# A change to a kernel

A Trainium2 kernel in raw Bass. Each change is traced through the code before it is run; then its result is given, and at the end why.

## The inputs

The reference program's inputs, by name, type and shape:

~~~text
x: float32 [4, 1024, 256]
ctx_768: float32 [4, 77, 192]
mask_BxS2_bk0: bool [4, 77]
L0_xattn_ln_x_g: float32 [192]
L0_xattn_ln_x_b: float32 [192]
L0_xattn_ln_l_g: float32 [256]
L0_xattn_ln_l_b: float32 [256]
L0_xattn_qn_g: float32 [64]
L0_xattn_kn_g: float32 [64]
L0_xattn_Wq: float32 [256, 256]
L0_xattn_Wkv: float32 [512, 192]
L0_xattn_Wlkv: float32 [512, 256]
L0_xattn_Wo: float32 [256, 256]
L0_xattn_bo: float32 [256]
L0_ffn_gate_w: float32 [64, 256]
L0_ffn_gate_bias: float32 [64]
L0_ffn_w_gate: float32 [64, 256, 128]
L0_ffn_w_up: float32 [64, 256, 128]
L0_ffn_w_down: float32 [64, 128, 256]
~~~

## The kernel

This version passes the check below. Parts that the changes do not touch are left out, as marked.

~~~python
from contextlib import ExitStack
import numpy as np
import concourse.bass as bass
from concourse import mybir
F32 = mybir.dt.float32
F32R = mybir.dt.float32r
BF16 = mybir.dt.bfloat16
U32 = mybir.dt.uint32
I32 = mybir.dt.int32
U8 = mybir.dt.uint8
ALU = mybir.AluOpType
ACT = mybir.ActivationFunctionType
AX = mybir.AxisListType
P = 128
B, S, D = 4, 1024, 256
NCTX, DCTX = 77, 192
H, DH = 4, 64
PR = H // 2
TPB = S // P
QT = 4
QW = QT * P
NKT = TPB + 1
# ... lines 23 to 29 stand in the diff
I = 128
ROUTE_SCALE = 2.5
# ... lines 32 to 38 left out
SIDE = 3
RING = 8
PLANES = 3
# ... lines 42 to 48 stand in the diff
BY_QUERIES = ((B - 1, 1),)
def key_order(b):
    return (0, 1, 2, 3, 4, 5, 6, 7, TPB) if b == 0 else (4, 5, 6, 7, 0, 1, 2, 3, TPB)
COST = {"z": {"act": 0.6}, "ln_turn": {"pe": 0.25, "act": 0.95}, "qk": {"pe": 1.3, "act": 1.2}, "split": {"pool": 1.3},
# ... lines 53 to 56 left out
        "qb": {"pe": 0.9, "act": 1.2}, "residual": {"pool": 3.2}, "proj": {"pe": 0.9, "dve": 1.1}, "store": {},
        "hn_scale": {"dve": 0.7}, "hn": {"act": 0.6}, "hn_turn": {"pe": 0.25, "act": 0.4},
        "logits": {"pe": 0.45, "act": 0.25}, "gates": {"dve": 0.9}, "group_sums": {"dve": 2.2}, "groups": {"dve": 0.9},
# ... lines 60 to 67 stand in the diff
          "count", "pos", "slots", "slot_ids", "weights", "scale_weights")
CHOICE_TIME = {"gates": 0.9, "group_sums": 2.2, "groups": 0.85, "mask_groups": 1.4, "bar_groups": 0.45,
               "best": 0.75, "replace": 1.2, "chosen": 0.45, "count": 0.9, "pos": 0.9, "slots": 1.4, "slot_ids": 0.4,
               "weights": 1.2, "scale_weights": 0.65}
# ... lines 72 to 78 stand in the diff
PHASE = 2 * NKT * PR
KEY_PACE = 4
# ... lines 81 to 85 left out
class Plan:
    def __init__(self):
        self.tasks, self.steps, self.blocks = [], [], []
        self.slots, self.load, self.at, self.newest, self.last_scatter = {}, {}, {}, {}, 0
        order = [(b, x, pr) for b in range(B) for x in range(2) for pr in range(PR)]
# ... lines 91 to 97 left out
        for n, blk in enumerate(order[1:]):
# ... lines 99 to 112 left out
        for x, q, at in LAST_ROUTES:
            rows_made = self.row_tasks(B - 1, x, q, q + 2)
            if q:
                last = rows_made.index(("hn", B - 1, x, QT - 1)) + 1
# ... lines 117 to 123 left out
        for g in range(n_slots):
            n, kt = g // 2, g // 2 % NKT
# ... lines 126 to 131 left out
            if g % 2 and kt == NKT - 1:
                self.add("o_copy", *order[n // NKT])
        for g in sorted(self.slots):
# ... lines 135 to 141 stand in the diff
                    B - 1, 1, q, q + 1):
                self.add(*t)
        self.schedule()
    def fill(self, g, cost):
        for e, c in cost.items():
            at = g
            while c > 0:
                have = self.load.get((e, at), 0.0)
                part = min(c, max(SLOT - have, 0.0))
# ... lines 151 to 153 left out
    def put(self, t, first, after=(), room=ROOM):
        first = max([first, self.newest.get(t[0], first)] + [self.at[k] + hop for k, hop in after])
# ... lines 156 to 164 left out
    def chain(self, tasks, first, after=(), pace=0):
        for n, t in enumerate(tasks):
            self.put(t, first + int(pace * n), after)
# ... lines 168 to 174 stand in the diff
    def keys(self, b, first, free, pace):
        begin = max(first, self.at[("stats", b, STATS_PIECES - 1)] + 1 if b else first)
# ... lines 177 to 201 left out
    def maxima(self, blk, first, due):
        b, x, pr = blk
        halves = (0, 1) if b == 0 else (1, 0)
        tasks = [("max", b, x, pr, t, half) for half in halves for t in range(QT)]
# ... lines 206 to 208 left out
        pace = max(due - 3 - first, 0) / len(tasks)
        after = [(("neg", *self.last_blk), 1)] if first > 0 else []
        for n, t in enumerate(tasks):
            made = [(("k_turn", b, QT * t[5] + QT - 1) if t[0] == "max" else ("mask_ctx", b), 1),
                    (("q_turn", b, QT * x + QT - 1), 1)]
            self.put(t, first + int(pace * n), after + made, 1)
        self.put(("neg", *blk), first, [(tasks[-1], 1), (tasks[-2], 1)], 0)
        self.put(("qb", *blk), first, [(("neg", *blk), 1), (("ql", b, KEY_PAIRS - 2), 1)], 0)
        self.last_blk = blk
    def route(self, half, first):
# ... lines 219 to 225 stand in the diff
                self.slots.setdefault(first + n // 4, []).append(t)
            first += len(tasks) // 4
        first = max(first, self.last_scatter)
        pace = 1.0 if half < (B - 2, 1) and x else 0.5
# ... lines 230 to 252 left out
    def route_tasks(self, b, x):
        out = [t for tiles in NORMED.get((b, x), ((0, QT),)) for t in self.row_tasks(b, x, *tiles)]
        last = out.index(("hn", b, x, QT - 1))
        out[last + 1:last + 1] = [("store", b, x), ("residual", b, 1) if x == 0 else ("residual", b + 1, 0)]
        for part in CHOSEN.get((b, x), ((0, QT),)):
# ... lines 258 to 261 left out
    def needs(self, t):
        kind = t[0]
# ... lines 264 to 267 left out
        if kind in ("z", "ln_turn", "split", "qk", "v", "q_turn", "k_turn"):
# ... lines 269 to 345 left out
        elif kind in ("max", "max_ctx"):
# ... lines 347 to 365 left out
            yield "sp", 0.2, [("store", c, y, "sp", 4.0)] + [("hn", c, y, q, "act") for q in range(QT)] if b + x else []
            yield "pool", 3.1, [(*t, "sp", 4.2 if b + x else 40.0)]
# ... lines 368 to 375 stand in the diff
            yield "sp", 0.2, [("proj", *t[1:], q, "dve") for q in range(QT)]
        elif kind == "hn_scale":
            b, x, piece, q0, q1 = t[1:]
            c, y = (b, 0) if x else (b - 1, 1)
            yield "dve", 0.65, [("proj", b, x, q, "dve") for q in range(q0, q1)] + (
# ... lines 381 to 395 left out
        elif kind in CHOICE:
# ... lines 397 to 399 left out
            done = [(CHOICE[n - 1], *t[1:], "dve")] if n else [("logits", b, x, q, "act") for q in range(q0, q1)]
# ... lines 401 to 404 left out
            if kind == "pos":
                yield "pe", 0.15 * (q1 - q0), done
                done = done + [(*t, "pe")]
# ... lines 408 to 416 left out
        elif kind == "scores":
            n = self.step_no[t[1:]]
            b, x, pr, kt = t[1:]
            done = []
# ... lines 421 to 424 left out
            if kt == 0:
                done.append(("qb", b, x, pr, "act"))
                if x == 0:
                    done.append(("kv_done", b, "sp", 4.5) if pr == 0 or not b else ("o_copy", b - 1, 1, 1, "sp", 4.5))
            yield "pe", 0.93, done
            done = [(*t, "pe", -0.46)]
            if n >= NPR:
                done.append(("values", *self.steps[n - NPR], "pe"))
# ... lines 433 to 455 stand in the diff
        if t == ("stats", 1, 0):
            return [("neg", 0, 0, 0, "dve")]
# ... lines 458 to 468 left out
    def schedule(self):
        tasks = self.tasks
        self.block_no = {k: n for n, k in enumerate(self.blocks)}
# ... lines 472 to 474 left out
        self.logits = [t for t in tasks if t[0] == "logits"]
# ... lines 476 to 479 left out
        for n, t in enumerate(tasks):
            parts = list(self.needs(t))
            for e, time, done in parts:
                done = done + self.behind(t, e)
                if e == "pe" and t[0] in UNITS:
                    done = done + [(*k, -time) for other, _, need in parts if other == UNITS[t[0]][1] for k in need
# ... lines 486 to 491 left out
        self.order = {e: [] for e in ENGINES}
        banks = [None] * SIDE
        filled = 0
        self.units = []
        def ready(e, n, t, time, done):
# ... lines 497 to 504 left out
            if e == "pe" and t[0] in UNITS:
                for i in range(UNITS[t[0]][0]):
                    last = banks[(filled + i) % SIDE]
# ... lines 508 to 537 left out
def build(nc, a, out):
    with ExitStack() as ctx:
        def sem(name):
            return ctx.enter_context(nc.semaphore(name))
# ... lines 542 to 548 stand in the diff
                 "slots_made", "rows_made", "scattered0", "scattered1",
                 *[f"w_early{n}" for n in range(3)], *[f"w_loaded{n}" for n in range(W_BUFS)],
# ... lines 551 to 554 left out
def rsqrt(v, link, x, shifted, y, t, pieces=range(4)):
# ... lines 556 to 563 left out
def layernorm_stats(v, link, s, m, b, piece):
    eps_v, scale, scale2, half, shifted = (m[n] for n in ("st_v", "ln_s", "st_r", "st_t", "st_i"))
    mean, var = m["mv"][:, :, 0], m["mv"][:, :, 1]
    lat = slice(0, TPB)
    if piece < 3:
# ... lines 569 to 571 left out
        for j in range(3 * piece, 3 * piece + 3):
            src = m["xin"][:, j, :] if j < TPB else m["xctx"][:]
            rj = P if j < TPB else NCTX
            i = v.bn_stats(m["bn"][0:rj, j, :], src)
        link(i)
    elif piece == 3:
        for j in range(NKT):
            rj = P if j < TPB else NCTX
# ... lines 580 to 597 left out
def program(nc, a, out, slot_rows, sums, s, ctx):
    def sb(name, shape, dt=F32):
        return ctx.enter_context(nc.sbuf_tensor(name, shape, dt))
    with ExitStack() as first:
        def sb_first(name, shape, dt=F32):
            return first.enter_context(nc.sbuf_tensor(name, shape, dt))
# ... lines 604 to 609 left out
        probs = sb_first("probs", [P, NPR, 2, QW])
        oT = sb_first("oT", [P, PR, QW])
# ... lines 612 to 633 left out
    ones = sb("ones_b", [P, P], BF16)
    slot_base = sb("slot_base", [P, E])
# ... lines 636 to 642 stand in the diff
    xin = pool_mem[:, x_at:raw_at].rearrange("p (t d) -> p t d", t=TPB)
    xctx = sb("xctx", [NCTX, DCTX])
# ... lines 645 to 678 left out
    ps_o = ctx.enter_context(nc.psum_tensor("ps_o", [P, 2, QW], F32))
    ps_u = ctx.enter_context(nc.psum_tensor("ps_u", [P, SIDE, 512], F32))
    m = locals()
    def parts(t, count, size):
        return [t[:, size * n:size * (n + 1)] for n in range(count)]
    w_at = parts(pool_2, 8, 3 * D) + parts(K0_2, 5, 3 * D) + parts(Q1a_2, 2, 3 * D) + parts(QL1a_2, 1, 3 * D)
    w_at += parts(Q0_2, 2, 3 * D) + parts(QL0_2, 1, 3 * D) + parts(sq_2, 1, 3 * D) + parts(st_2, 2, 3 * D)
    w_at += parts(K1_2, 5, 3 * D) + parts(Kb_2, 5, 3 * D) + parts(probs_2, 2, 3 * D) + parts(Q1b_2, 2, 3 * D)
    w_at += parts(qbT1_2, 1, 3 * D) + parts(wqkv_lo_2, 2, 3 * D)
# ... lines 688 to 694 stand in the diff
    sum_at = [parts(K1_2, 2, size) + parts(Q0_2, 1, size) + parts(Q1a_2, 1, size),
              parts(pool_2, 3, size) + parts(Kb_2, 1, size), parts(K0_2, 2, size) + parts(Kb_2, 2, size)[1:]
              + parts(Q1b_2, 1, size)]
# ... lines 698 to 701 left out
    units, steps, blocks = plan.units, plan.steps, plan.blocks
    unit_no = {u: i for i, u in enumerate(units)}
    step_no = {u: i for i, u in enumerate(steps)}
    block_no = {u: i for i, u in enumerate(blocks)}
# ... lines 706 to 720 left out
    def bank(u):
        return ps_u[:, unit_no[u] % SIDE, :]
    def wait_full(eng, u):
        eng.wait_ge(s["unit_full"], unit_no[u] + 1)
    def wait_empty(eng, u):
        eng.wait_ge(s["emptied_" + owner(u)], emptied[unit_no[u]])
    def wait_block(eng, blk):
        eng.wait_ge(s["values_done"], NKT * (block_no[blk] + 1))
    def rows_of(j):
        return P if j < TPB else NCTX
# ... lines 731 to 736 stand in the diff
        return raw[:, at % 2].rearrange("p c a (g e) d -> p (c a g) e d", e=2)
    def made(b, j, each=NKT, of=1):
# ... lines 739 to 755 left out
    with ExitStack() as inner, nc.Block() as block:
        inner.enter_context(nc.allow_non_contiguous_dma(reason="small constants"))
        @block.sync
        def _(sp):
            def fill_slots(half):
                mine = slice(half * E // 2, (half + 1) * E // 2)
                sp.dma_start(slot_rows.rearrange("(e p t) r -> p e (t r)", p=P, t=2)[:, mine, :],
                             empty.rearrange("p t r -> p (t r)").unsqueeze(1).to_broadcast([P, E // 2, 2 * ROW])
                             ).then_inc(s["filled"], 16)
# ... lines 765 to 863 left out
        def _(pool):
            n_pool = 0
            def link(ins):
                nonlocal n_pool
                n_pool += 1
                ins.then_inc(s["pool_step"], 1)
                pool.wait_ge(s["pool_step"], n_pool)
            link(pool.memset(ident[:], 0.0))
            pool.affine_select(out=ident[:], in_=ident[:], compare_op=ALU.not_equal, fill=1.0, base=0,
                               pattern=[[-1, P]], channel_multiplier=1).then_inc(s["const_made"], 1)
            pool.memset(rows[1][:], 0.0)
            link(pool.memset(empty, 0.0))
            pool.iota(empty[:, :, D:D + 1], pattern=[[P, 2], [0, 1]], base=NTOK, channel_multiplier=1,
                      allow_small_or_imprecise_dtypes=True).then_inc(s["empty_made"], 1)
            pool.wait_ge(s["empty_made"], 1)
# ... lines 879 to 886 stand in the diff
            pool.iota(slot_base[:], pattern=[[CAP, E]], base=1, channel_multiplier=0,
                      allow_small_or_imprecise_dtypes=True)
            pool.iota(token_id[:], pattern=[[P, TPB]], base=0, channel_multiplier=1,
                      allow_small_or_imprecise_dtypes=True).then_inc(s["const_made"], 1)
            pool.wait_ge(s["w_split"], 1)
            pool.tensor_tensor(wqkv[1][:], wqkv_raw, wqkv[0][:].bitcast(F32), ALU.subtract).then_inc(s["w_split"], 1)
            def scatter(b, x, q, k):
                n = part_no[(b, x, q)]
                if k == 0:
# ... lines 896 to 898 left out
                    pool.wait_ge(s["filled"], 16 * FILLS)
# ... lines 900 to 905 left out
            for t in plan.order["pool"]:
# ... lines 907 to 920 left out
                elif kind == "split":
# ... lines 922 to 927 left out
                    pool.tensor_tensor(low, whole, high.bitcast(F32), ALU.subtract).then_inc(s["split_made"], 1)
                elif kind == "norm_q":
                    b, pair = t[1:]
# ... lines 931 to 937 stand in the diff
                    b, pair = t[1:]
                    at = KEY_PAIRS * b + pair
                    mine = keys_of(pair)
# ... lines 941 to 944 left out
                elif kind == "ql":
# ... lines 946 to 950 left out
                    if b > x:
                        wait_full(pool, ("qb", b - 1 - x, x, PR - 1, 1))
                    for i in range(2):
                        mine = slice(PR * i, PR * (i + 1))
# ... lines 955 to 979 left out
        def _(pe):
# ... lines 981 to 984 left out
            for t in plan.order["pe"]:
# ... lines 986 to 1039 left out
                elif kind == "max":
                    b, x, n, k, half = t[1:]
# ... lines 1042 to 1045 left out
                    for i in range(2):
                        free_bank((*t, i))
                        pe.matmul(bank((*t, i))[:, :], queries(b, x)[0][:, 2 * pr + i, tile * P:(tile + 1) * P],
                                  K[b % 2][:, 2 * pr + i, half * 512:(half + 1) * 512], start=True, stop=True
                                  ).then_inc(s["unit_full"], 1)
                elif kind == "max_ctx":
# ... lines 1052 to 1056 left out
                    for k in range(QT):
                        pr, tile = of_block(b, x, n, k)
                        for i in range(2):
                            part = slice(DH * i, DH * (i + 1))
                            ins = pe.matmul(bank((*t, i))[:, k * NCP:(k + 1) * NCP],
                                            queries(b, x)[0][part, 2 * pr + i, tile * P:(tile + 1) * P],
                                            K[b % 2][part, 2 * pr + i, S:NK], start=(k == 0), stop=(k == QT - 1),
                                            skip_group_check=True)
                            if k == QT - 1:
                                ins.then_inc(s["unit_full"], 1)
                elif kind == "qb":
                    b, x, pr = t[1:]
                    pe.wait_ge(s["neg_made"], 2 * PR * b + PR * x + pr + 1)
                    pe.wait_ge(s["ql_made"], (KEY_PAIRS - 1) * (b + 1))
                    for hh in range(2):
# ... lines 1072 to 1076 left out
                        i.then_inc(s["unit_full"], 1)
                elif kind == "scores":
                    b, x, pr, kt = t[1:]
                    n = step_no[t[1:]]
                    rk = rows_of(kt)
                    if kt == 0:
                        wait_empty(pe, ("qb", b, x, pr, 1))
# ... lines 1084 to 1090 stand in the diff
                        if u >= NSC:
                            pe.wait_ge(s["probs_made"], u - NSC + 1)
                        if (b, x) in BY_QUERIES:
                            for e in range(2):
                                h, mine = 2 * hh + e, slice(2 * P * e, 2 * P * (e + 1))
# ... lines 1096 to 1098 left out
                                i = pe.matmul(dst[:, mine], Kb[:, h, kt * P:kt * P + rk],
                                              qbT[block_no[(b, x, pr)] % 2][:, hh, mine], start=False, stop=(e == 1),
                                              skip_group_check=True)
# ... lines 1102 to 1107 left out
                elif kind == "values":
                    b, x, pr, kt = t[1:]
                    n = step_no[t[1:]]
# ... lines 1111 to 1138 stand in the diff
                        i = pe.matmul(bank(t)[:, 0:D], oT[:, pr, tile * P:(tile + 1) * P], wo[:, pr, :],
                                      start=(pr == 0), stop=(pr == PR - 1))
                    i.then_inc(s["unit_full"], 1)
                elif kind == "hn_turn":
# ... lines 1143 to 1146 left out
                    i.then_inc(s["unit_full"], 1)
                elif kind == "logits":
# ... lines 1149 to 1153 left out
                    i.then_inc(s["unit_full"], 1)
                elif kind == "pos":
                    n = pos_units.index(t)
                    if n == 0:
                        pe.wait_ge(s["const_made"], 2)
                    pe.wait_ge(s["sel_made"], n + 1)
                    first, end = t[3:]
                    for tile in range(first, end):
                        dst = bank(t)[:, tile * E:(tile + 1) * E]
                        pe.matmul(dst, tri[:], selb[:, tile, :], start=(tile == first), stop=False,
                                  skip_group_check=True)
                        i = pe.matmul(dst, ones[:], carry[:, tile, :], start=False, stop=(tile == end - 1),
                                      skip_group_check=True)
                    i.then_inc(s["unit_full"], 1)
# ... lines 1168 to 1209 left out
        def _(act):
            act.wait_ge(s["wqkv_in"], 16 * 3)
            act.activation(wqkv[0][:], wqkv_raw, ACT.Copy).then_inc(s["w_split"], 1)
            for t in plan.order["act"]:
# ... lines 1214 to 1216 left out
                if kind == "z":
                    b, j = t[1:]
                    at = made(b, j)
                    rj, w = rows_of(j), (D if j < TPB else DCTX)
# ... lines 1221 to 1227 left out
                    act.activation(z[0:rj, at % 2, 0:w], src, ACT.Identity, scale=ln_s[0:rj, j:j + 1],
                                   bias=ln_nb[0:rj, j:j + 1]).then_inc(s["z_made"], 1)
                elif kind == "ln_turn":
                    b, j = t[1:]
                    at = made(b, j)
                    rj = rows_of(j)
# ... lines 1234 to 1238 left out
                    if b and plan.split(*before):
                        act.wait_ge(s["split_made"], split_no(*before) + 1)
# ... lines 1241 to 1244 left out
                    for c in range(2):
                        i = act.activation(ln_slot(at)[0:w, c, 0:rj], bank(t)[0:w, c * P:c * P + rj], ACT.Identity,
                                           scale=g_[:, c:c + 1], bias=b_[:, c:c + 1])
                    i.then_inc(s["emptied_act"], 1)
                elif kind == "qk":
                    b, j = t[1:]
                    rj = rows_of(j)
# ... lines 1252 to 1259 left out
                    act.activation(raw[0:rj, pair % 2, c0:2, key_order(b).index(j) % 2].rearrange("p c h d -> p c (h d)"),
                                   src.rearrange("p (c d) -> p c d", d=D), ACT.Copy)
                    act.activation(sq[0:rj, at % 2, H * c0:2 * H, :], src, ACT.Square).then_inc(s["emptied_act"], 1)
                elif kind == "v":
                    b, j = t[1:]
# ... lines 1265 to 1273 stand in the diff
                    act.wait_ge(s["normed"], at + 1)
                    if at:
# ... lines 1276 to 1281 left out
                    mine = of_tiles(pair)
                    act.activation(quarters[:, mine, 0:4:3, :], raw_pairs(at)[:, mine], ACT.Copy
                                   ).then_inc(s["hi_made"], 1)
                elif kind == "q_turn":
# ... lines 1286 to 1288 left out
                    if b and j == 0:
                        wait_block(act, (b - 1, 0, PR - 1))
                    act.activation(dst[:, :, at * P:(at + 1) * P], bank(t).rearrange("p (h q) -> p h q", h=H), ACT.Copy
                                   ).then_inc(s["emptied_act"], 1)
                elif kind == "k_turn":
                    b, j = t[1:]
                    rj = rows_of(j)
                    act.activation(K[b % 2][:, :, j * P:j * P + rj],
                                   bank(t).rearrange("p (h q) -> p h q", h=H)[:, :, 0:rj], ACT.Copy
                                   ).then_inc(s["emptied_act"], 1)
                elif kind == "qb":
                    b, x, pr = t[1:]
                    n = block_no[(b, x, pr)]
                    if n >= 2:
                        wait_block(act, blocks[n - 2])
                    for hh in range(2):
                        wait_full(act, (*t, hh))
                        act.activation(qbT[n % 2][:, hh, :], bank((*t, hh))[0:VW, :], ACT.Copy
                                       ).then_inc(s["emptied_act"], 1)
                elif kind == "scores":
                    b, x, pr, kt = t[1:]
                    n = step_no[t[1:]]
                    if n >= NPR:
# ... lines 1312 to 1318 stand in the diff
                    for hh in range(2):
                        u = 2 * n + hh
                        act.wait_ge(s["scores_full"], u + 1)
                        if kt < TPB:
                            act.activation(probs[:, n % NPR, hh, :], ps_s[:, u % NSC, :], ACT.Exp
                                           ).then_inc(s["probs_made"], 1)
                        else:
                            act.activation(probs[0:rk, n % NPR, hh, :], ps_s[0:rk, u % NSC, :], ACT.Exp,
                                           bias=mask_bias[:, b:b + 1]).then_inc(s["probs_made"], 1)
                elif kind == "o_copy":
                    b, x, pr = t[1:]
                    n = block_no[t[1:]]
# ... lines 1331 to 1346 stand in the diff
                    if tile == plan.normed_with(b, x, tile)[0]:
                        act.wait_ge(s["hn_scaled"], scaled_no[plan.normed_with(b, x, tile)[0], b, x] + 1)
                    if tile == 0:
                        if b == 0:
                            act.wait_ge(s["filled"], 16 * FILLS)
                        else:
                            act.wait_ge(s[f"scattered{x}"], HALF_SCATTERS * b)
                    act.activation(rows[x][:, tile, 0:D], xres[:, tile, :], ACT.Identity,
                                   scale=c_y[:, tile:tile + 1], bias=c_nb[:, tile:tile + 1]).then_inc(s["hn_made"], 1)
                elif kind == "hn_turn":
# ... lines 1357 to 1361 left out
                    act.activation(hnT[:, n % 2, :, :], bank(t)[:, 0:2 * P].rearrange("p (c q) -> p c q", c=2),
                                   ACT.Copy).then_inc(s["emptied_act"], 1)
                elif kind == "logits":
# ... lines 1365 to 1367 left out
                    act.activation(th[:, tile, :], bank(t)[:, 0:E], ACT.Tanh, scale=0.5
                                   ).then_inc(s["emptied_act"], 1)
            def copy(e):
# ... lines 1371 to 1373 left out
                act.activation(xT[e % 2], ps_x[:, e % 2, :, :], ACT.Copy).then_inc(s["turned_copied"], 1)
# ... lines 1375 to 1387 left out
        def _(v):
            n_vec = 0
            def link(ins):
                nonlocal n_vec
                n_vec += 1
                ins.then_inc(s["vec_step"], 1)
                v.wait_ge(s["vec_step"], n_vec)
            v.memset(carry[:], 0.0)
            v.memset(g4[:], 3e38)
            v.memset(mv[:], 1.0)
            for piece in range(STATS_PIECES):
# ... lines 1399 to 1405 stand in the diff
            v.tensor_scalar(masked[:], kept[:], 0.0, None, ALU.is_equal).then_inc(s["mask_made"], 1)
            n_part = 0
            for t in plan.order["dve"]:
# ... lines 1409 to 1427 left out
                elif kind == "rs":
                    b, pair, piece = t[1:]
                    at = KEY_PAIRS * b + pair
                    r, y, half, shifted = (norms(k, at, pair) for k in (rs_v, rs_y, rs_t, rs_i))
# ... lines 1432 to 1439 left out
                elif kind == "max":
                    b, x, pr, tile, half = t[1:]
                    for i in range(2):
                        wait_full(v, (*t, i))
                        v.tensor_reduce(mp[:, i, tile, half:half + 1], bank((*t, i))[:, :], AX.X, ALU.max
                                        ).then_inc(s["emptied_vec"], 1)
                elif kind == "mask_ctx":
                    b = t[1]
# ... lines 1448 to 1454 stand in the diff
                    link(v.tensor_tensor(ctx_first, first_key.to_broadcast(by_head),
                                         masked[:, b, :].unsqueeze(1).to_broadcast(by_head), ALU.mult))
                    link(v.tensor_tensor(ctx_keys, ctx_keys.bitcast(F32), kept[:, b, :].unsqueeze(1).to_broadcast(by_head),
                                         ALU.mult))
                    v.tensor_tensor(ctx_keys, ctx_keys.bitcast(F32), ctx_first, ALU.add).then_inc(s["ctx_masked"], 1)
                elif kind == "max_ctx":
                    for i in range(2):
                        wait_full(v, (*t, i))
                        v.tensor_reduce(mp[:, i, :, 2:3], bank((*t, i))[:, 0:QT * NCP].rearrange("p (q k) -> p q k", q=QT),
                                        AX.X, ALU.max).then_inc(s["emptied_vec"], 1)
                elif kind == "neg":
# ... lines 1466 to 1469 left out
                    if (b, x) in BY_QUERIES:
                        i = v.tensor_scalar(queries(b, x)[1][:, :, 2 * pr:2 * pr + 2, DH].rearrange(
                            "p (g i) t -> p g i t", i=2), mx[:].rearrange("p i (g t) -> p g i t", g=PR), -1.0, None, ALU.mult)
                    else:
# ... lines 1474 to 1491 stand in the diff
                    v.tensor_tensor(xres[:, tile, :], xres[:, tile, :], bank(t)[:, 0:D], ALU.add
                                    ).then_inc(s["emptied_vec"], 1)
# ... lines 1494 to 1496 left out
                elif kind == "hn_scale":
                    b, x, piece, q0, q1 = t[1:]
                    mine = slice(q0, q1)
# ... lines 1500 to 1507 left out
                elif kind == "gates":
                    n_part += 1
                    wait_empty(v, ("logits", b, x, tiles.stop - 1))
# ... lines 1511 to 1658 left out
~~~

## The check

Each version is built for the chip and then run in the instruction-level simulator with its race detector on. The run must end, and the outputs must be finite and agree with the reference within bounds. A version can fail by a data race, a semaphore race, a deadlock, NaN or inf, wrong values, a read of memory that it has not written, or a refusal by the build. The simulator fills memory that was never written with NaN and refuses most reads of bytes that still belong to an earlier tile.

## Change 1, to the kernel above

~~~diff
--- before.py
+++ after.py
@@ -23,7 +23,9 @@
 NCP = NCTX + 1
 NK = S + NCP
 VW = DH + 1
-VP = 3 * DH
+VP = 2 * DH
+QD = 32
+HQ = QW // 2
 NSC = 3
 E, TOPK, G, TG, CAP = 64, 8, 8, 4, 256
 EG = E // G
@@ -42,7 +44,7 @@
 JOIN_PARTS = 4
 W_FREE = (16, 22, 39)
 W_BUFS = W_FREE[-1]
-NPR = 2
+NPR = 3
 KEY_PAIRS = (NKT + 1) // 2
 NORMED = {(B - 1, 0): ((0, 2), (2, 4)), (B - 1, 1): ((0, 2), (2, 3), (3, 4))}
 CHOSEN = {(B - 1, 0): ((0, 2), (2, 4))}
@@ -60,8 +62,8 @@
         "mask_groups": {"dve": 1.4}, "bar_groups": {"dve": 0.45}, "best": {"dve": 0.9},
         "replace": {"dve": 1.2}, "chosen": {"dve": 0.45}, "count": {"dve": 0.8}, "pos": {"pe": 0.6, "dve": 0.9},
         "slots": {"dve": 1.5}, "slot_ids": {"dve": 0.4}, "weights": {"dve": 1.2}, "scale_weights": {"dve": 0.65},
-        "scat": {"pool": 1.3}, "scale": {"dve": 2.3}, "lag": {}}
-SCORES, VALUES, COPIES = {"pe": 0.95, "act": 1.2}, {"pe": 1.75}, {"act": 2.4}
+        "scat": {"pool": 1.3}, "lag": {}, "recip": {"dve": 1.85}, "spread": {"pe": 0.9, "dve": 1.0}}
+SCORES, VALUES, COPIES = {"pe": 0.95, "act": 1.2}, {"pe": 1.5}, {"act": 0.65}
 SLOT = 2.4
 STATS_PIECES = 9
 CHOICE = ("gates", "group_sums", "groups", "mask_groups", "bar_groups", "best", "replace", "chosen",
@@ -72,7 +74,7 @@
 ENGINES = ("pe", "act", "dve", "pool", "sp")
 UNITS = {"ln_turn": (1, "act"), "qk": (1, "act"), "v": (1, "act"), "q_turn": (1, "act"), "k_turn": (1, "act"),
          "max": (2, "dve"), "max_ctx": (2, "dve"), "qb": (2, "act"), "proj": (1, "dve"), "hn_turn": (1, "act"),
-         "logits": (1, "act"), "pos": (1, "dve")}
+         "logits": (1, "act"), "pos": (1, "dve"), "spread": (1, "dve")}
 PATIENCE = 0.3
 FILLS = 5
 HALF_SCATTERS = 16 * QT * TOPK
@@ -135,7 +137,7 @@
             if g >= n_slots:
                 for t in self.slots[g]:
                     self.add(*t)
-        for t in [("scale", *order[-1], q) for q in range(2)]:
+        for t in (("recip", *order[-1]), ("spread", *order[-1])):
             self.add(*t)
         for q in (2, 3):
             for t in self.row_tasks(B - 1, 1, q, q + 1) + [("store", B - 1, 1)] * (q == 3) + self.choice_tasks(
@@ -168,7 +170,7 @@
             after = [(t, 0 if n + 1 < len(tasks) and set(COST[tasks[n + 1][0]]) == set(COST[t[0]]) else 1)]
         return after
     def scales(self, blk, first):
-        self.chain([("scale", *blk, q) for q in range(2)], first + 1, pace=2)
+        self.chain([("recip", *blk), ("spread", *blk)], first + 1, pace=1)
     def stats(self, b, first):
         self.put(("x_next", b), first, [(("z", b - 1, TPB), 1)])
         self.chain([("stats", b, n) for n in range(STATS_PIECES)], first, [(("x_next", b), 4)])
@@ -219,7 +221,7 @@
         b, x = half
         tasks = self.route_tasks(b, x)
         if half < (B - 2, 1):
-            self.chain(tasks, first, [(("scale", b, x, PR - 1, 1), 1)])
+            self.chain(tasks, first, [(("spread", b, x, PR - 1), 1)])
             first = self.at[tasks[-1]] + 1
         else:
             for n, t in enumerate(tasks):
@@ -368,8 +370,8 @@
         elif kind == "proj":
             b, x, q = t[1:]
             c, y = (b, 0) if x else (b - 1, 1)
-            yield "pe", 0.88, [("scale", b, x, q // 2, q % 2, "dve")] if (b, x) in BY_QUERIES else [
-                ("scale", b, x, pr, q // 2, "dve") for pr in range(PR)]
+            yield "pe", 0.88, [("spread", b, x, q // 2, "dve")] if (b, x) in BY_QUERIES else [
+                ("spread", b, x, pr, "dve") for pr in range(PR)]
             yield "dve", 1.15, [(*t, "pe"), ("residual", b, x, "pool")] + (
                 [("hn_scale", c, y, 3, *self.normed_with(c, y, QT - 1), "dve")] if b + x else [])
         elif kind == "store":
@@ -433,23 +435,28 @@
             yield "act", 1.2, done
         elif kind == "values":
             b, x, pr, kt = t[1:]
-            done = [("scores", *t[1:], "act", -0.6)]
+            done = [("scores", *t[1:], "act")]
             n = self.block_no[t[1:4]]
             if kt == 0 and n:
                 done.append(("o_copy", *self.blocks[n - 1], "act"))
-            yield "pe", 1.75, done
+                if n >= 2:
+                    done.append(("recip", *self.blocks[n - 2], "dve"))
+            yield "pe", 1.5, done
         elif kind == "o_copy":
             n = self.block_no[t[1:]]
             done = [("values", *t[1:], NKT - 1, "pe")]
-            if n:
-                done += [("scale", *self.blocks[n - 1], q, "dve") for q in range(2)]
-                if t[3] == 0:
-                    done.append(("proj", *self.blocks[n - 1][:2], QT - 1, "pe"))
-            yield "act", 2.4, done
+            if n and t[3] == 0:
+                done.append(("proj", *self.blocks[n - 1][:2], QT - 1, "pe"))
+            yield "act", 0.65, done
             if t[2:] == (1, 1) or t[1:] == (B - 1, 0, PR - 1):
                 yield "sp", 0.3, [("values", *t[1:], NKT - 1, "pe")]
-        elif kind == "scale":
-            yield "dve", 2.35, [("o_copy", *t[1:4], "act")]
+        elif kind == "recip":
+            n = self.block_no[t[1:]]
+            yield "dve", 1.85, [("values", *t[1:], NKT - 1, "pe")] + (
+                [("spread", *self.blocks[n - 1], "pe")] if n else [])
+        elif kind == "spread":
+            yield "pe", 0.9, [("recip", *t[1:], "dve")]
+            yield "dve", 1.0, [(*t, "pe"), ("o_copy", *t[1:], "act")]
     def behind(self, t, e):
         if t == ("residual", 0, 0) and e == "pool":
             return [("qb", 0, 0, 0, "act")]
@@ -542,7 +549,7 @@
         slot_rows = nc.dram_tensor("slot_rows", [E * CAP, ROW], F32).ap()
         sums = [nc.dram_tensor(f"sum{n}", [NTOK + DUMP, D], F32).ap() for n in range(1, PLANES)]
         names = ["x_loaded", "ctx_loaded", "wqkv_in", "wkvx_in", "qk_g_in", "misc_in", "mask_loaded", "mask_made", "ctx_masked",
-                 "const_made", "empty_made", "pads_made", "filled", "vec_step", "pool_step", "stats_done", "z_made", "split_made", "w_split", "unit_full",
+                 "const_made", "empty_made", "pads_made", "ones_made", "gam_made", "recip_made", "filled", "vec_step", "pool_step", "stats_done", "z_made", "split_made", "w_split", "unit_full",
                  "emptied_act", "emptied_vec", "squares_summed", "rs_made", "normed", "hi_made", "lo_made", "ql_made",
                  "kb_copied0", "kb_copied1", "neg_made", "scores_full", "probs_made", "values_done",
                  "o_copied", "o_scaled", "xres_loaded", "xres_based", "x2_stored", "hn_scaled", "hn_made", "sel_made",
@@ -636,7 +643,8 @@
     token_id = sb("token_id", [P, TPB])
     x_at, raw_at = PR * NKT * VP, PR * NKT * VP + TPB * D
     V = [pool_mem[:, 0:x_at].rearrange("p (g t d) -> p g t d", g=PR, t=NKT), V1[:]]
-    den = sb("den", [P, QW])
+    rden = sb("rden", [P, HQ])
+    ones_q, spread = sb("ones_q", [P, QD]), sb("spread", [P, 2, P])
     staged = probs[:].rearrange("p n h q -> p (n h q)")
     wqkv_raw = staged[:, 0:2 * 3 * D].rearrange("p (c d) -> p c d", c=2)
     qk_g = staged[:, 2 * 3 * D:2 * 3 * D + 2 * DH]
@@ -688,7 +696,8 @@
     xr = parts(wqkv_2, 2, 2 * ROW) + parts(wkvx_2, 1, 2 * ROW) + parts(rows0_2, 2, 2 * ROW)
     xr += parts(rows1_2, 2, 2 * ROW) + parts(qbT0_2, 1, 2 * ROW)
     xr = [k.rearrange("p (t r) -> p t r", t=2) for k in xr]
-    y_out = [k.rearrange("p (t d) -> p t d", t=2) for k in parts(V1_2, 6, 2 * D) + parts(oT_2, 2, 2 * D)]
+    y_out = [k.rearrange("p (t d) -> p t d", t=2) for k in parts(V1_2, 4, 2 * D) + parts(oT_2, 2, 2 * D) + parts(
+        probs_2[:, 2 * 3 * D:], 2, 2 * D)]
     xT = [k.rearrange("p (c q) -> p c q", c=2) for k in parts(QL1b_2, 2, 2 * CAP)]
     silu, hid = parts(xres_2, 4, CAP)[0:2], parts(xres_2, 4, CAP)[2:4]
     size = NTOK // P // JOIN_PARTS * D
@@ -731,6 +740,8 @@
     def queries(b, x):
         return (Q0, QL0) if x == 0 else (Q1[b % 2], QL1[b % 2])
     quarters = st[:].rearrange("p c a (g e) d -> p (c a g) (e d)", e=2).rearrange("p k (f d) -> p k f d", f=4)
+    def dens(b, x, pr):
+        return ps_o[:, 1, HQ * (block_no[(b, x, pr)] % 2):HQ * (block_no[(b, x, pr)] % 2 + 1)]
     def of_block(b, x, n, k):
         return (k // 2, 2 * n + k % 2) if (b, x) in BY_QUERIES else (n, k)
     def raw_pairs(at):
@@ -879,8 +890,16 @@
             link(pool.memset(Kb[DH:VW, :, :].bitcast(F32), 1.0))
             link(pool.memset(K[1][:, :, NK - 1:NK].bitcast(F32), 0.0))
             pool.memset(K[0][:, :, NK - 1:NK].bitcast(F32), 0.0).then_inc(s["pads_made"], 1)
-            for v_ in V:
-                pool.memset(v_[:, :, :, DH:2 * DH], 1.0).then_inc(s["pads_made"], 1)
+            pool.memset(ones_q[:], 1.0)
+            link(pool.memset(spread[:], 0.0))
+            for h in range(2):
+                for c in range(2):
+                    k = DH * h + QD * c
+                    i = pool.memset(spread[k:k + 1, c, DH * h:DH * (h + 1)], 1.0)
+                    if (h, c) != (1, 1):
+                        link(i)
+            i.then_inc(s["ones_made"], 1)
+            pool.wait_ge(s["ones_made"], 1)
             link(pool.memset(ones[:], 1.0))
             pool.affine_select(out=tri[:], in_=ones[:], compare_op=ALU.is_gt, fill=0.0, base=0, pattern=[[1, P]],
                                channel_multiplier=-1)
@@ -931,7 +950,7 @@
                     at = KEY_PAIRS * b + pair
                     mine = raw[:, at % 2, 0].rearrange("p a h d -> p (a h) d")
                     if at == 0:
-                        pool.wait_ge(s["pads_made"], 2)
+                        pool.wait_ge(s["gam_made"], 1)
                     pool.tensor_tensor(mine, mine, gam[:].unsqueeze(1).to_broadcast(
                         [P, 2 * H, DH]), ALU.mult).then_inc(s["normed"], 1)
                 elif kind == "lo":
@@ -1084,7 +1103,7 @@
                         if x == 0:
                             pe.wait_ge(s[f"kb_copied{pr}"], 32 * (b + 1))
                             if b == 0:
-                                pe.wait_ge(s["pads_made"], 2)
+                                pe.wait_ge(s["pads_made"], 1)
                     for hh in range(2):
                         h, u = 2 * pr + hh, 2 * n + hh
                         dst = ps_s[0:rk, u % NSC, :]
@@ -1111,28 +1130,43 @@
                     rk = rows_of(kt)
                     if kt == 0:
                         if n == 0:
-                            pe.wait_ge(s["pads_made"], 4)
+                            pe.wait_ge(s["ones_made"], 1)
                         else:
                             pe.wait_ge(s["o_copied"], block_no[(b, x, pr)])
-                    for hh in range(2):
-                        pe.wait_ge(s["probs_made"], 2 * n + hh + 1)
-                        if (b, x) in BY_QUERIES:
-                            for e in range(2):
-                                mine = slice(2 * P * e, 2 * P * (e + 1))
-                                i = pe.matmul(ps_o[:, e, 2 * P * hh:2 * P * (hh + 1)],
-                                              V[b % 2][0:rk, hh, kt, DH * e:DH * e + P], probs[0:rk, n % NPR, hh, mine],
-                                              start=(kt == 0 and hh == 0), stop=(kt == NKT - 1 and hh == 1),
-                                              skip_group_check=True)
-                            continue
-                        i = pe.matmul(ps_o[:, hh, :], V[b % 2][0:rk, pr, kt, DH * hh:DH * hh + P],
-                                      probs[0:rk, n % NPR, hh, :], start=(kt == 0), stop=(kt == NKT - 1))
+                            if block_no[(b, x, pr)] >= 2:
+                                pe.wait_ge(s["recip_made"], block_no[(b, x, pr)] - 1)
+                    pe.wait_ge(s["probs_made"], 2 * n + 2)
+                    first, last = kt == 0, kt == NKT - 1
+                    p_ = probs[0:rk, n % NPR]
+                    if (b, x) in BY_QUERIES:
+                        for hh in range(2):
+                            for g in range(4):
+                                pe.matmul(ps_o[QD * g:QD * (g + 1), 0, HQ * hh:HQ * (hh + 1)],
+                                          V[b % 2][0:rk, hh, kt, QD * g:QD * (g + 1)],
+                                          p_[:, hh, HQ * (g // 2):HQ * (g // 2 + 1)], start=(first and hh == 0),
+                                          stop=(last and hh == 1), skip_group_check=True)
+                    else:
+                        for g in range(4):
+                            pe.matmul(ps_o[QD * g:QD * (g + 1), 0, :], V[b % 2][0:rk, pr, kt, QD * g:QD * (g + 1)],
+                                      p_[:, g // 2, :], start=first, stop=last, skip_group_check=True)
+                    for g in range(4):
+                        hh, part = (g % 2, g // 2) if (b, x) in BY_QUERIES else (g // 2, g % 2)
+                        i = pe.matmul(dens(b, x, pr)[QD * g:QD * (g + 1), :], ones_q[0:rk, :],
+                                      p_[:, hh, HQ * part:HQ * (part + 1)], start=first, stop=last, skip_group_check=True)
                     i.then_inc(s["values_done"], 1)
+                elif kind == "spread":
+                    pe.wait_ge(s["recip_made"], block_no[t[1:]] + 1)
+                    for c in range(2):
+                        i = pe.matmul(bank(t)[:, HQ * c:HQ * (c + 1)], spread[:, c, :], rden[:], start=(c == 0),
+                                      stop=(c == 1), skip_group_check=True)
+                    i.then_inc(s["unit_full"], 1)
                 elif kind == "proj":
                     b, x, tile = t[1:]
-                    if (b, x) in BY_QUERIES:
-                        pe.wait_ge(s["o_scaled"], 2 * block_no[(b, x, tile // 2)] + tile % 2 + 1)
+                    pr, part = (tile // 2, tile % 2) if (b, x) in BY_QUERIES else (PR - 1, tile // 2)
+                    if part == 0:
+                        pe.wait_ge(s["o_scaled"], block_no[(b, x, pr)] + 1)
                     else:
-                        pe.wait_ge(s["o_scaled"], 2 * block_no[(b, x, PR - 1)] + tile // 2 + 1)
+                        wait_empty(pe, ("spread", b, x, pr))
                     if (b, x, tile) == (0, 0, 0):
                         pe.wait_ge(s["misc_in"], 16 * 4)
                     for pr in range(PR):
@@ -1265,9 +1299,7 @@
                     rj = rows_of(j)
                     if j == key_order(b)[0] and b >= 2:
                         wait_block(act, (b - 2, 1, PR - 1))
-                    v_pairs = V[b % 2].rearrange("p g t (k d) -> p g t k d", d=DH)
-                    act.activation(v_pairs[0:rj, :, j, 0:3:2, :], bank(t)[0:rj, 0:D].rearrange(
-                        "p (g k d) -> p g k d", g=PR, k=2), ACT.Copy).then_inc(s["emptied_act"], 1)
+                    act.activation(V[b % 2][0:rj, :, j, :], bank(t)[0:rj, 0:D].rearrange("p (g d) -> p g d", g=PR), ACT.Copy).then_inc(s["emptied_act"], 1)
                 elif kind == "hi":
                     b, pair = t[1:]
                     at = KEY_PAIRS * b + pair
@@ -1312,7 +1344,7 @@
                         act.wait_ge(s["values_done"], n - NPR + 1)
                     if n == 0:
                         act.wait_ge(s["w_split"], 2)
-                        act.wait_ge(s["pads_made"], 4)
+                        act.wait_ge(s["gam_made"], 1)
                     if b == 0 and kt == TPB:
                         act.wait_ge(s["mask_made"], 1)
                     rk = rows_of(kt)
@@ -1331,16 +1363,11 @@
                     wait_block(act, t[1:])
                     if pr == 0 and n:
                         wait_full(act, ("proj", *blocks[n - 1][:2], QT - 1))
-                    if n:
-                        act.wait_ge(s["o_scaled"], 2 * n)
-                    for hh in range(2):
-                        mine, other = slice(DH * hh, DH * (hh + 1)), slice(DH * (1 - hh), DH * (2 - hh))
-                        if (b, x) in BY_QUERIES:
-                            act.activation(oT[mine, :, 2 * P * pr:2 * P * (pr + 1)],
-                                           ps_o[mine, hh, :].rearrange("p (g q) -> p g q", g=PR), ACT.Copy)
-                        else:
-                            act.activation(oT[mine, pr, :], ps_o[mine, hh, :], ACT.Copy)
-                        i = act.activation(den[mine, :], ps_o[other, hh, :], ACT.Copy)
+                    if (b, x) in BY_QUERIES:
+                        i = act.activation(oT[:, :, HQ * pr:HQ * (pr + 1)],
+                                           ps_o[:, 0, :].rearrange("p (g q) -> p g q", g=PR), ACT.Copy)
+                    else:
+                        i = act.activation(oT[:, pr, :], ps_o[:, 0, :], ACT.Copy)
                     i.then_inc(s["o_copied"], 1)
                 elif kind == "hn":
                     b, x, tile = t[1:]
@@ -1399,7 +1426,7 @@
                 layernorm_stats(v, link, s, m, 0, piece)
             v.wait_ge(s["qk_g_in"], 16)
             v.scalar_tensor_tensor(gam[:], qk_g[:, 0:DH], DH ** -0.5, qk_g[:, DH:2 * DH], ALU.mult, ALU.mult
-                                   ).then_inc(s["pads_made"], 1)
+                                   ).then_inc(s["gam_made"], 1)
             v.wait_ge(s["mask_loaded"], 32)
             v.tensor_scalar(mask_bias[:], mask_u8[:], BIG, -BIG, ALU.mult, ALU.add)
             link(v.memset(kept[:, :, NCTX:NCP], 0))
@@ -1448,7 +1475,7 @@
                     wait_empty(v, ("k_turn", b, TPB))
                     wait_empty(v, ("k_turn", b, 0))
                     if b == 0:
-                        v.wait_ge(s["pads_made"], 2)
+                        v.wait_ge(s["pads_made"], 1)
                         v.wait_ge(s["mask_made"], 1)
                     ctx_keys, first_key = K[b % 2][:, :, S:NK], K[b % 2][:, :, 0:1].bitcast(F32)
                     by_head = (P, H, NCP)
@@ -1474,18 +1501,24 @@
                         i = v.tensor_scalar(queries(b, x)[1][:, 2 * pr:2 * pr + 2, :, DH:VW], mx[:].unsqueeze(3), -1.0,
                                             None, ALU.mult)
                     i.then_inc(s["neg_made"], 1)
-                elif kind == "scale":
-                    b, x, pr, half = t[1:]
-                    mine = slice(2 * P * half, 2 * P * (half + 1))
-                    v.wait_ge(s["o_copied"], block_no[t[1:4]] + 1)
-                    if (b, x) in BY_QUERIES:
-                        tile = 2 * pr + half
-                        sums_ = den[:].rearrange("p (g q) -> p g q", g=PR)[:, :, half * P:(half + 1) * P]
-                        out_ = oT[:, :, tile * P:(tile + 1) * P]
-                    else:
-                        sums_, out_ = den[:, mine], oT[:, pr, mine]
-                    link(v.reciprocal(sums_, sums_))
-                    v.tensor_tensor(out_, out_, sums_, ALU.mult).then_inc(s["o_scaled"], 1)
+                elif kind == "recip":
+                    n = block_no[t[1:]]
+                    wait_block(v, t[1:])
+                    if n:
+                        wait_full(v, ("spread", *blocks[n - 1]))
+                    v.reciprocal(rden[:], dens(*t[1:])).then_inc(s["recip_made"], 1)
+                elif kind == "spread":
+                    b, x, pr = t[1:]
+                    v.wait_ge(s["o_copied"], block_no[t[1:]] + 1)
+                    wait_full(v, t)
+                    for half in range(2):
+                        if (b, x) in BY_QUERIES:
+                            tile = 2 * pr + half
+                            by_ = bank(t).rearrange("p (g q) -> p g q", g=PR)[:, :, half * P:(half + 1) * P]
+                            out_ = oT[:, :, tile * P:(tile + 1) * P]
+                        else:
+                            by_, out_ = bank(t)[:, HQ * half:HQ * (half + 1)], oT[:, pr, HQ * half:HQ * (half + 1)]
+                        v.tensor_tensor(out_, out_, by_, ALU.mult).then_inc(s["emptied_vec" if half else "o_scaled"], 1)
                 elif kind == "proj":
                     b, x, tile = t[1:]
                     v.wait_ge(s["xres_based"], QT * (2 * b + x) + tile + 1)
~~~

### Trace

1. Hunks in order.
- Constants: `VP` 192 to 128, `QD = 32`, `HQ = 256`, `NPR` 2 to 3 (grows `probs`, `staged`).
- Plan: `scale` becomes `recip` and `spread`; `spread` joins `UNITS` with one `ps_u` bank, owner dve; `needs` edges follow.
- Semaphores: `ones_made`, `gam_made`, `recip_made`.
- SBUF: `den` replaced by `rden` [128, 256], `ones_q` [128, 32], `spread` [128, 2, 128]; `y_out` recut.
- `dens`: half of `ps_o[:, 1, :]` by block parity.
- Pool: V pad memsets go; `ones_q` and `spread` memsets come; `pads_made` waits renumbered.
- PE: `values` as 32-column tiles into `ps_o[:, 0]` and `dens`; new `spread`; `proj` waits.
- ACT: `v` copy dense, `o_copy` reads `ps_o[:, 0]` only.
- DVE: `recip`, `spread`.

2. Counts. `pads_made` had four increments (pool pad 1, V pads 2, `gam` 1); now only the `K[0]` memset remains, so waits for 1 are exact. `gam_made` and `ones_made` have one increment each. The ACT wait `gam_made` 1 protects `qk_g`, which lies in `staged` over `probs`. `o_scaled` rises once per block (half 0), and `proj` waits for `block_no + 1`. Half 1 raises `emptied_vec` once, matching `"spread": (1, "dve")`. All counts agree.

3. Constants on pool. `k = DH * h + QD * c` gives partitions 0, 32, 64, 96, one partition each, columns 0:64 or 64:128. The zero memset is linked before them, and three of the four are linked. `pool.memset(ones_q[:], 1.0)` carries no increment; the linked `spread` memset follows it, each Q7 core doing its 16 partitions in FIFO order, so `ones_made` comes after it. PE waits `ones_made` 1 at step n = 0, ahead of any `spread` matmul on the same queue.

4. Values, ordinary block. V is [.., 128] per pair: head 0 in 0:64, head 1 in 64:128. g = 0..3 takes columns 32g:32g+32 with `p_[:, g // 2, :]`, writing partitions 32g.. of bank 0, 512 columns. Heads match: g = 0, 1 head 0; g = 2, 3 head 1. Each g has `start=first`; the Trainium skill, PSUM — Partial Sum Buffer, states that a start clears the bank only on the quadrants written, so the four groups are independent. For `BY_QUERIES`, hh = 0 starts, hh = 1 finds columns 256:512 clear and overwrites at kt = 0, then adds. Correct.

5. Denominators. Quadrant g of `dens` holds the sums of head g // 2, query half g % 2. `spread[:, c, :]` picks partition 64h + 32c into output rows 64h.., columns 256c..: head h, half c. For `BY_QUERIES`, quadrant g = 2·part + hh; h plays part (head in pair), c plays hh (pair), the same as `oT`'s g axis. All 128 partitions × 256 columns of `dens` are written before `recip`, so `rden` is whole and the zero rows multiply finite values. A start of block n+1 clears bits of block n's half but not data; block n's group is finished by then on the same PE queue.

6. Does anything keep `recip` of block n apart from PE writes into bank 1? `ps_o` is [128, 2, 512] fp32, so `ps_o[:, 1, :]` is exactly one 2 KiB bank. `dens` of block 0 is bytes 0:1024, of block 1 bytes 1024:2048, both on all four quadrants.
- DVE: `wait_block(v, t[1:])` (`values_done` ≥ 9 for block 0), then `v.reciprocal(rden[:], dens(*t[1:]))`.
- PE, block 1, kt = 0: `pe.wait_ge(s["o_copied"], 1)`; the `recip_made` wait needs `block_no >= 2` and is skipped. It then writes `dens` of block 1 in bank 1.
- Block 5: waits `o_copied` ≥ 5 and `recip_made` ≥ 4, which is `recip` of block 3, not block 4. Block 15: `recip_made` ≥ 14, block 13.
- `o_copied` comes from ACT, which waits only on `values_done` and an earlier `proj`; it carries nothing about `recip` of block n.
- In `needs`, `values` at kt = 0 lists `("recip", *self.blocks[n - 2], "dve")` only.

7. An indirect order? If `spread` of block n stood on PE before the `values` of block n+1 at kt = 0, its wait `recip_made` ≥ n+1 would close the gap. `o_copy` is costed 0.65 against 1.85 for `recip`, both released by the last `values` of block n, so `values` of block n+1 becomes ready first. In the other direction `recip` of block n waits for no `values` of block n+1. The scheduler lines (497 to 537) are left out; no printed wait orders the pair.

8. Effect. The same skill page states that two engines on one bank × quadrant collide whether they touch the same bytes or disjoint columns, and that guarding must be by bank × quadrant, not by address. The parity split protects bytes only: the DVE read of columns 0:256 and the PE write of columns 256:512 share bank 1 on every quadrant, unordered, from block 0 against block 1 onward. The removed `o_copy` had read both banks on ACT before `o_copied`, which is what held PE off; that guard now covers bank 0 alone.

9. Other new pairs. ACT reads bank 0 while DVE reads bank 1: different banks. `rden` rewrite waits `wait_full(v, ("spread", *blocks[n - 1]))`; its read waits `recip_made` ≥ n+1. The removed `act.wait_ge(s["o_scaled"], 2 * n)` guarded `den`; `oT[:, pr]` reuse at pr = 0 waits `proj`, which waited both halves of `spread` of pr = 1, issued on DVE after pr = 0.

10. The `spread` bank. The `spread` branch shows no `free_bank(t)`; neither does the printed `pos` branch, and lines 986 to 1039, where a common call could stand, are left out. Start on c = 0 clears the bank's bits, so c = 1 overwrites columns 256:512. DVE takes one PSUM input there, which is legal.

11. Shapes. `V1` is 2·9·128 = 2304 elements, four parts of 512 fit. `probs` is 3·2·512 = 3072; `w_at` takes 0:1536, `y_out` takes 1536:2560, disjoint. Waits of the expert phase on those bytes are left out. SBUF: `probs` +4096 B, `den` −2048, new tiles +1024 +128 +1024, `V1` shrinks if sized by `VP`; small. Operands `ones_q`, `spread`, `rden`, `probs` are all fp32, and outputs start at 0/32/64/96 as the Trainium skill's TensorE: Matmul & The Clock Gate page requires.

12. Weighing. Counts, layout and written-bits close. The open fault is steps 6 to 8: `recip` of block 0 reads bank 1 while `values` of block 1 writes its other half, with no semaphore between them, and this repeats per block. A build refusal over the tiled matmuls or single-partition memsets would come earlier but no printed line supports one. The forecast is a PSUM bank conflict reported as a race.

Verdict before the run: it fails with a data race (chance of passing: 27 in 100).

### Result

The version failed with a data race.

~~~text
PsumBankConflict: PSUM bank conflict (core 0): PE WRITE(ps_o) and the earlier DVE READ(ps_o) both use PSUM bank 4, partitions 0-31, and nothing orders them: the earlier instruction is DVE instruction #213 and engine PE is only synchronized with DVE instructions through #211.
Prior Instruction I-10817 : DVE Reciprocal wait:S[values_done]>=9 out=[dt.float32@rden_set:[[256, 128], [1, 256]]] in=[dt.float32@ps_o_set+512:[[1024, 128], [1, 256]]]  update:S[recip_made]++1
Current Instruction I-2733 :  PE Matmult out=[dt.float32@ps_o_set+768:[[1024, 32], [1, 256]]] in=[dt.float32@probs_set:[[3072, 128], [1, 256]], dt.float32@ones_q_set:[[32, 128], [1, 32]]] start_tensor_calc=True stop_tensor_calc=False tile_size=(128, 32) tile_position=(0, 0) 
~~~

## Trying a fix

Steps 6 to 8 found this. DVE #213 is the `Reciprocal` behind `values_done` >= 9, block 0 reading `ps_o` from element 512; the PE matmul at +768 opens block 1's `dens` in bank 4, synchronized with DVE only through #211. `values` must wait for the preceding block's `recip`, in code and `needs` alike.

~~~diff
--- before.py
+++ after.py
@@ -440,6 +440,5 @@
             if kt == 0 and n:
                 done.append(("o_copy", *self.blocks[n - 1], "act"))
-                if n >= 2:
-                    done.append(("recip", *self.blocks[n - 2], "dve"))
+                done.append(("recip", *self.blocks[n - 1], "dve"))
             yield "pe", 1.5, done
         elif kind == "o_copy":
@@ -1134,6 +1133,5 @@
                         else:
                             pe.wait_ge(s["o_copied"], block_no[(b, x, pr)])
-                            if block_no[(b, x, pr)] >= 2:
-                                pe.wait_ge(s["recip_made"], block_no[(b, x, pr)] - 1)
+                            pe.wait_ge(s["recip_made"], block_no[(b, x, pr)])
                     pe.wait_ge(s["probs_made"], 2 * n + 2)
                     first, last = kt == 0, kt == NKT - 1
~~~

Block m now waits for `recip_made` >= m, which block m-1 supplies, so each bank-1 read precedes the next block's write. The new edge runs backwards: `recip` of m-1 needs `values` of m-1 and `spread` of m-2, never `values` of m. Space and increments are unchanged. The risk is the left-out scheduler, which must place that `spread` before those `values` on PE, or a later fault that this stop hid; passing is more likely than not. Chance of passing: 76 in 100.

The patched version passed the check.

The run confirms that `recip_made` >= `block_no` closes the conflict, that the left-out scheduler could place the new edge, and that the check finds no second fault behind it; it was not run on a chip. The patch cures the fault. It gives up the overlap of a block's `recip` with the next block's `values`, so the parity halves of `dens` no longer serve any overlap. The edit in `needs` was not tested alone.

## Why change 1 failed

The rule is in the Trainium skill, PSUM — Partial Sum Buffer: two engines must be kept apart per bank × quadrant, even on disjoint columns. That page reports an error status and wrong reads for such overlaps, so a run on the chip would go wrong whenever they coincide (not run). In the kernel before the change, ACT read both banks of `ps_o` before raising `o_copied`, and PE waited for that.

The trace in hindsight. The forecast was right. Step 6 decided it, with step 8 supplying the bank × quadrant rule. The result settles step 7: no scheduled `spread` ordered PE behind `recip` of block 0. It also settles step 12: the build accepted the tiled matmuls and single-partition memsets. Steps 7 and 10 rested on left-out lines; step 11 assumed the unprinted shape of `V1` and left the expert-phase waits open. The patched version leaves the PE `spread` branch and `y_out` alone, and it passed in the simulator.

To carry over. When a change double-buffers a PSUM region by halves of one bank, or moves a PSUM read to another engine, check that something orders the next matmul after every earlier access by another engine to that bank × quadrant, not merely to the same columns.
